# A change to a kernel

A Trainium2 kernel in raw Bass. Each change is traced through the code before it is run; then its result is given, and at the end why.

## The inputs

From the reference program:

~~~python
kernel_name = 'mk_adaln_ffn_d1_seqx_r4_36aad2'
~~~

The reference program's inputs, by name, type and shape:

~~~text
x: float32 [32, 64, 512]
itok_B_1_198: int32 [32]
L0_cond_weights: float32 [200, 64, 64]
L0_ffn_gate_W_packed: int32 [4096, 256]
L0_ffn_gate_scales: float32 [4096, 16]
L0_ffn_up_W_packed: int32 [4096, 256]
L0_ffn_up_scales: float32 [4096, 16]
L0_ffn_down_W_packed: int32 [512, 2048]
L0_ffn_down_scales: float32 [512, 128]
~~~

## The kernel

This version passes the check below. Parts that the changes do not touch are left out, as marked.

~~~python
from contextlib import ExitStack
import concourse.bass as bass
from concourse import mybir
F32 = mybir.dt.float32
F16 = mybir.dt.float16
I32 = mybir.dt.int32
U16 = mybir.dt.uint16
U32 = mybir.dt.uint32
ALU = mybir.AluOpType
ACT = mybir.ActivationFunctionType
AX = mybir.AxisListType
P = 128
G = 4
R = 32
N = 512
# ... lines 16 to 21 left out
EXP_BITS = 0x7F800000
CODE_MASK = 0x8E00
CODE_EXP = 14
GATE, UP, DOWN = range(3)
# ... lines 26 to 29 left out
X, V, Z = range(3)
BANK_OF = {1: V, 6: V, 7: V, 4: V, 2: X, 5: Z, 3: Z}
OPENS = (1, 2, 5)
C22, C11, C21, C12 = range(4)
QUAD_BANK = {C11: X, C21: V, C12: Z, C22: X}
# ... lines 35 to 38 left out
FIRST_ORDER = ((GATE, C11), "tile 0", (GATE, C21), "tile 1", (UP, C11), "turn", (UP, C21), "spread", (GATE, C12),
               (GATE, C22), (UP, C12), (UP, C22))
SECOND_ORDER = (0, 1, (GATE, C11), (GATE, C21), 2, (UP, C11), 3, (UP, C21), 4, (GATE, C12), 5, (GATE, C22), 6,
                (UP, C12), 7, (UP, C22))
PRODUCT = {key: n for n, key in enumerate(k for k in UNIT_ORDER if type(k) is tuple)}
FIRST_PRODUCT = {key: n for n, key in enumerate(k for k in FIRST_ORDER if type(k) is tuple)}
SUM = {key: n for n, key in enumerate((C11, C22, C12))}
COPY = {key: n for n, key in enumerate((1, 6, 7))}
KEPT_AT = {1: 0, 6: 1, 7: 2}
QUAD_AT = {C11: 0, C12: 1, C22: 2}
QUAD = {key: n for n, key in enumerate((C11, C22, C21, C12))}
FIRST_QUAD = {key: n for n, key in enumerate((C11, C21, C12, C22))}
# ... lines 51 to 56 stand in the diff
    SAMPLES, _, D = cond_w.shape
    MLP = gate_q.shape[0]
    TOK = B * D
    TT = TOK // P
    KC = H // P
    PAIRS = MLP // (2 * P)
    UNITS = 2 * PAIRS
    HP = R // 2
    SCALES = MLP * H // R // P
    LOADS = 2 * G
    assert C == 64 and D == 64 and TT == 2 * TILES and KC == 4 and H == N
    ctx = ExitStack()
    with ctx:
        def sb(name, shape, dt):
            return ctx.enter_context(nc.sbuf_tensor(name, shape, dt))
        def sem(name):
            return ctx.enter_context(nc.semaphore(name))
        acc = sb("acc", [P, TT, H], F32)
        hidden = sb("hidden", [P, 2, OPERANDS, 2, 2, N], F16)
        w_hi = sb("w_hi", [P, 2, 2, OPERANDS, 2, P], F16)
        w_lo = sb("w_lo", [P, 2, 2, OPERANDS, 2, P], F16)
        w_down = sb("w_down", [P, 2, 3, 2, H], F16)
        split = sb("split", [P, 2, 2, QUADS, N], F16)
        packed = sb("packed", [P, 3, N], I32)
        scales = sb("scales", [P, 3, 32], F32)
        scale_now = sb("scale_now", [P, 3, 32], F32)
        shifted = sb("shifted", [P, 2, N], I32)
# ... lines 84 to 89 left out
        h_full = sb("h_full", [P, KC, 2 * N], F32)
        w_max = sb("w_max", [P, 3], F32)
        w_top = sb("w_top", [P, 3], F32)
        w_factor = sb("w_factor", [P, 3], F32)
        h_max = sb("h_max", [P, 2, TILES // 2 + 1], F32)
        h_most = sb("h_most", [P, 2], F32)
        behind = sb("behind", [P, P], I32)
        identity = sb("identity", [P, P], F32)
        ones = sb("ones", [3, P], F32)
        w_largest = sb("w_largest", [3, 1], F32)
        w_diagonal = sb("w_diagonal", [3, 3], F32)
        h_largest = sb("h_largest", [1, 2], F32)
        h_top = sb("h_top", [P, 2], F32)
# ... lines 103 to 106 left out
        down_unit = sb("down_unit", [P, 2], F32)
# ... lines 108 to 110 left out
        who_first = sb("who_first", [1, B], I32)
        held_first = sb("held_first", [1, B], I32)
        held_full = sb("held_full", [1, B], F32)
        chan = sb("chan", [P, TT], I32)
        row = sb("row", [P, TT], U32)
        bank = ctx.enter_context(nc.psum_tensor("bank", [P, 8, N], F32))
        all_scales = hidden[:, 1].rearrange("p o s k t -> p (o s k t)")[:, 0:2 * 3 * (SCALES + 1)].bitcast(
            F32).rearrange("p (k s) -> p k s", k=3)
        mix = split[:, 0, 1].rearrange("p q t -> p (q t)").bitcast(F32).rearrange("p (t d) -> p t d", d=D)
        raw = [h_full, hidden[:, 1, T4:].rearrange("p o s k t -> p (o s k t)").bitcast(F32).rearrange(
# ... lines 121 to 126 stand in the diff
        def both_banks(n):
            return bank[:, 2 * BANK_OF[n]:2 * BANK_OF[n] + 2, :]
        def quad_bank(kind, q):
            return bank[:, 2 * QUAD_BANK[q] + kind, :]
        def half_bank(n, b):
# ... lines 132 to 137 stand in the diff
        chan_made = sem("chan_made")
        who_held = sem("who_held")
        who_spread = sem("who_spread")
        row_made = sem("row_made")
        scales_loaded = [sem(f"scales_loaded{k}") for k in range(3)]
        least_set = sem("least_set")
        w_max_done = sem("w_max_done")
        behind_made = sem("behind_made")
        identity_made = sem("identity_made")
        w_max_turned = sem("w_max_turned")
        w_largest_done = sem("w_largest_done")
        w_diagonal_done = sem("w_diagonal_done")
        w_top_done = sem("w_top_done")
        w_power_done = sem("w_power_done")
        w_factor_done = sem("w_factor_done")
        h_ready = sem("h_ready")
        h_full_done = sem("h_full_done")
# ... lines 155 to 159 left out
        h_power_done = sem("h_power_done")
# ... lines 161 to 169 left out
        mix_gathered = [sem(f"mix_gathered{k}") for k in range(TT)]
# ... lines 171 to 182 left out
        tile_done = sem("tile_done")
# ... lines 184 to 189 left out
        acc_done = sem("acc_done")
        stored = sem("stored")
        x_tok = x.rearrange("(t b) c h -> t (b c) h", b=2)
        out_tok = out.rearrange("(t b) c h -> t (b c) h", b=2)
# ... lines 194 to 211 left out
        def col(i, kind, c):
            return w_col[:, piece(i, kind, c) % 4, :]
# ... lines 214 to 220 left out
        def operand_half(j, lo, which):
            if which == B12:
                return spare[(2 if j else 0) if not lo else (0 if j else 1)]
            return hidden[:, j, which, lo]
        def load_x(engine, k):
            tiles = slice(k * 2, k * 2 + 2)
            engine.dma_start(acc[:, tiles, :], x_tok[tiles].rearrange("t p h -> p t h")).then_inc(x_loaded[k], 16)
        def load_packed(engine, i, kind):
            words, scale = ((gate_q, gate_s), (up_q, up_s), (down_q, down_s))[kind]
            run = 2 if kind == DOWN else KC
            for g in range(G):
                to = slice(g * R, (g + 1) * R)
# ... lines 233 to 235 left out
                else:
                    w_from = words[i * 2 * P:(i + 1) * 2 * P, g * KC * HP:(g + 1) * KC * HP]
                    s_from = scale[i * 2 * P:(i + 1) * 2 * P, g * KC:(g + 1) * KC]
                engine.dma_start(packed[to, kind, :].rearrange("r (b w) -> r b w", w=run * HP),
                                 w_from.rearrange("(b r) w -> r b w", r=R)).then_inc(packed_loaded[kind], 16)
                engine.dma_start(scales[to, kind, :].rearrange("r (b k) -> r b k", k=run),
                                 s_from.rearrange("(b r) k -> r b k", r=R)).then_inc(packed_loaded[kind], 16)
# ... lines 243 to 250 left out
        def _(sp):
            sp.dma_start(who_first[:, :], itok.rearrange("(o b) -> o b", o=1)).then_inc(who_first_loaded, 16)
            def load(i, kind):
                if i:
                    sp.wait_ge(shift_done, 6 * (i - 1) + 2 * kind + 2)
                    sp.wait_ge(scale_done, 3 * (i - 1) + kind + 1)
                load_packed(nc.sync, i, kind)
            def load_scales(kind):
                sp.dma_start(all_scales[:, kind, 0:SCALES],
                             (gate_s, up_s, down_s)[kind].rearrange("(p n) k -> p (n k)", p=P)
                             ).then_inc(scales_loaded[kind], 16)
            load_x(nc.sync, 2)
# ... lines 263 to 272 stand in the diff
            load_packed(nc.sync, 0, UP)
            for k in (5, 6, 7):
                load_x(nc.sync, k)
            load_packed(nc.sync, 0, DOWN)
# ... lines 277 to 286 stand in the diff
                nc.gpsimd.iota(chan[b * C:(b + 1) * C, :], [[0, TT]], base=0,
# ... lines 288 to 294 stand in the diff
                    in_=cond_w.rearrange("s c d -> (s c) d"),
                    in_offset=bass.IndirectOffsetOnAxis(ap=row[:, t:t + 1], axis=0)
                ).then_inc(gathered, 16)
            def scale(i, kind, c):
                pool.wait_ge(codes_done, 3 * i + kind + 1)
                pool.wait_ge(scale_done, 3 * i + kind + 1)
                if piece(i, kind, c) >= 2:
                    pool.wait_ge(w_col_done, piece(i, kind, c) - 1)
                nc.gpsimd.tensor_tensor(
                    w_row[:, c, :].rearrange("p (b i t) -> p t b i", t=2, i=HP),
                    codes[:, :, c * 256:(c + 1) * 256].bitcast(F16).rearrange("p t (b i) -> p t b i", i=HP),
                    scale_now[:, kind, c * 16:(c + 1) * 16].unsqueeze(1).unsqueeze(3).to_broadcast([P, 2, 16, HP]),
                    ALU.mult).then_inc(w_row_done, 1)
            def sums(i, kind):
                a1, a2 = (col(i, kind, c).rearrange("p (a k r) -> p k a r", k=KC, r=R) for c in range(2))
                s = [w_sum[:, n].rearrange("p k (a r) -> p k a r", r=R) for n in range(4)]
                done = 4 * (2 * (i - 1) + kind)
                pool.wait_ge(w_col_done, piece(i, kind, 1) + 1)
                if done:
                    pool.wait_ge(w_hi_done, half(i, GATE, 3) if kind == UP else half(i - 1, UP, 3))
                    pool.wait_ge(w_lo_done, half(i, GATE, 3) if kind == UP else half(i - 1, UP, 3))
                nc.gpsimd.tensor_tensor(s[0], a2[:, 0:2], a2[:, 2:4], ALU.add).then_inc(w_sum_done, 1)
                nc.gpsimd.tensor_tensor(s[2], a1[:, 0:2], a2[:, 0:2], ALU.subtract).then_inc(w_sum_done, 1)
                pool.wait_ge(w_sum_done, done + 1)
# ... lines 319 to 332 stand in the diff
                        lo[:, FIRST21:FIRST22 + 1].rearrange("p o k (a r) -> p (o k) a r", r=R), a2,
                        hi[:, FIRST21:FIRST22 + 1].rearrange("p o k (a r) -> p (o k) a r", r=R),
                        ALU.subtract).then_inc(w_lo_done, 1)
                    return
                pool.wait_ge(w_hi_done, half(i, kind, 3))
                pool.wait_ge(w_sum_done, 4 * (2 * (i - 1) + kind) + 4)
                nc.gpsimd.tensor_tensor(lo[:, S1:S4 + 1], w_sum[:, :], hi[:, S1:S4 + 1],
                                        ALU.subtract).then_inc(w_lo_done, 1)
                nc.gpsimd.tensor_tensor(
                    lo[:, A22].rearrange("p k (a r) -> p k a r", r=R), a2[:, 2:4],
                    hi[:, A22].rearrange("p k (a r) -> p k a r", r=R), ALU.subtract).then_inc(w_lo_done, 1)
            def down_lo(i, c):
                pool.wait_ge(w_hi_done, half(i, DOWN, c + 1))
                nc.gpsimd.tensor_tensor(
                    w_down[:, i % 2, 1, :, c * 256:(c + 1) * 256].rearrange("p k (b r) -> p k b r", r=R),
                    col(i, DOWN, c).rearrange("p (b k r) -> p k b r", k=2, r=R),
                    w_down[:, i % 2, 0, :, c * 256:(c + 1) * 256].rearrange("p k (b r) -> p k b r", r=R),
                    ALU.subtract).then_inc(w_lo_done, 1)
            def hidden_lo(j, which):
                pool.wait_ge(h_hi_done[j], operand(which))
                if j and which == B12:
                    pool.wait_ge(product_done, products_before(1))
                nc.gpsimd.tensor_tensor(operand_half(j, 1, which), scaled_of(j, which), operand_half(j, 0, which),
                                        ALU.subtract).then_inc(h_lo_done[j], 1)
# ... lines 357 to 364 stand in the diff
                    scale(0, DOWN, 0)
                    scale(0, DOWN, 1)
                    hidden_lo(0, B12)
                    hidden_lo(0, B22)
                    scale(1, GATE, 0)
                    scale(1, GATE, 1)
                    down_lo(0, 0)
                    down_lo(0, 1)
                elif u == 1:
                    sums(1, GATE)
                    hidden_lo(1, B12)
                    hidden_lo(1, B22)
                    hidden_lo(0, T1)
# ... lines 378 to 386 stand in the diff
                    scale(1, DOWN, 1)
                    down_lo(1, 0)
                    down_lo(1, 1)
                elif i < PAIRS and u % 2 == 0:
                    scale(i, GATE, 0)
                    scale(i, GATE, 1)
                    if u == 2:
                        for which in (T1, T2, T3, T4):
# ... lines 395 to 407 stand in the diff
                    down_lo(i, 0)
                    down_lo(i, 1)
        @block.scalar
        def _(act):
            def keep_half(j, n, b):
                act.wait_ge(h_ready, TILES * j + 2 * n + b + 1)
                t = 2 * n if j else H_ORDER[2 * n]
                nc.scalar.activation(
                    raw[j][:, :, t * P:(t + 2) * P].rearrange("p k (i b d) -> p k i b d", i=2, b=2)[:, :, :, b],
                    half_bank(n, b), ACT.Copy).then_inc(h_full_done, 1)
# ... lines 418 to 430 left out
            def weights_hi(i, kind, stage):
                hi = w_hi[:, i % 2, kind]
                if stage == 3:
                    act.wait_ge(w_sum_done, 4 * (2 * (i - 1) + kind) + 4)
                    nc.scalar.activation(hi[:, S1:S4 + 1], w_sum[:, :], ACT.Copy).then_inc(w_hi_done, 1)
                    return
                act.wait_ge(w_col_done, piece(i, kind, stage - 1) + 1)
                if i >= 2:
                    act.wait_ge(product_done, products_before(2 * (i - 1)))
                a = col(i, kind, stage - 1).rearrange("p (a k r) -> p k a r", k=KC, r=R)
                if stage == 1 or i == 0:
                    first_block = A11 if stage == 1 else FIRST21
                    nc.scalar.activation(hi[:, first_block:first_block + 2].rearrange("p o k (a r) -> p (o k) a r", r=R), a,
                                         ACT.Copy).then_inc(w_hi_done, 1)
                else:
                    nc.scalar.activation(hi[:, A22].rearrange("p k (a r) -> p k a r", r=R), a[:, 2:4],
                                         ACT.Copy).then_inc(w_hi_done, 1)
            def down_hi(i, c):
                act.wait_ge(w_col_done, piece(i, DOWN, c) + 1)
                if i >= 2:
                    act.wait_ge(tile_done, TILES * 2 * (i - 1))
                to = (slice(None), i % 2, 0, slice(None), slice(c * 256, (c + 1) * 256))
                nc.scalar.activation(
                    w_down[to].rearrange("p k (b r) -> p k b r", r=R),
                    col(i, DOWN, c).rearrange("p (b k r) -> p k b r", k=2, r=R), ACT.Copy).then_inc(w_hi_done, 1)
                act.wait_ge(w_hi_done, half(i, DOWN, c + 1))
                nc.scalar.activation(w_down[:, i % 2, 2, :, c * 256:(c + 1) * 256], w_down[to], ACT.Copy,
# ... lines 458 to 462 left out
            def gelu(u, q):
                unit = gate_unit[:, u % 2:u % 2 + 1]
                if u < 2 or q == C21:
# ... lines 466 to 468 left out
                    to = first[:, :] if q == C21 else part[:, GATE, QUAD_AT[q], :]
                    nc.scalar.activation(to, quad_bank(GATE, q), ACT.Gelu_apprx_tanh, scale=unit).then_inc(gelu_done, 1)
# ... lines 471 to 474 left out
            def inter_hi(u, q):
                act.wait_ge(inter_done, quad(u, q))
                if u >= 2:
                    act.wait_ge(tile_done, TILES * (u - 1))
                source = first[:, :] if q == C21 else part[:, GATE, QUAD_AT[q], :]
                nc.scalar.activation(split[:, 0, u % 2, q, :], source, ACT.Copy,
# ... lines 481 to 492 left out
            weights_hi(0, GATE, 1)
            keep_half(0, 3, 0)
            keep_half(0, 3, 1)
            weights_hi(0, GATE, 2)
# ... lines 497 to 503 left out
            weights_hi(0, UP, 1)
            weights_hi(0, UP, 2)
# ... lines 506 to 526 left out
            weights_hi(1, GATE, 1)
            weights_hi(1, GATE, 2)
# ... lines 529 to 535 left out
            weights_hi(1, GATE, 3)
# ... lines 537 to 540 left out
            weights_hi(1, UP, 1)
            inter_hi(1, C21)
            weights_hi(1, UP, 2)
            gelu(1, C12)
            weights_hi(1, UP, 3)
# ... lines 546 to 548 left out
            for u in range(2, UNITS):
                i = u // 2 + 1
                more = i < PAIRS
                even = u % 2 == 0
# ... lines 553 to 558 left out
                if u == 3:
                    weights_hi(i, GATE, 3)
                if more and not even:
                    weights_hi(i, UP, 1)
                if u > 2:
                    keep_product(u, 6)
                inter_hi(u, C11)
                if u == 2:
                    down_hi(1, 1)
                if more and not even:
                    weights_hi(i, UP, 2)
                keep_product(u, 7)
# ... lines 571 to 579 stand in the diff
                    hidden_hi(1, T3)
# ... lines 581 to 595 stand in the diff
        def _(dve):
            nc.vector.memset(ones[:, :], 1.0).then_inc(identity_made, 1)
            dve.wait_ge(who_first_loaded, 16)
            nc.vector.tensor_scalar(held_first[:, :], who_first[:, :], 0.0, float(SAMPLES - 1), ALU.max,
                                    ALU.min).then_inc(who_first_held, 1)
            nc.vector.tensor_scalar(held_full[:, :], who_first[:, :], 0.0, float(SAMPLES - 1), ALU.max,
                                    ALU.min).then_inc(who_held, 1)
            dve.wait_ge(chan_made, 2)
            dve.wait_ge(who_spread, 1)
            for b in range(2):
                side = slice(b * C, (b + 1) * C)
                nc.vector.scalar_tensor_tensor(row[side, :], held_ps[side, :].rearrange("p (t b) -> p b t", b=2)[:, b],
                                               float(C), chan[side, :], ALU.mult, ALU.add).then_inc(row_made, 1)
            nc.vector.memset(all_scales[:, :, SCALES:], LEAST).then_inc(least_set, 1)
            nc.vector.memset(h_max[:, :, TILES // 2:], LEAST).then_inc(least_set, 1)
            dve.wait_ge(behind_made, 1)
            nc.vector.tensor_scalar(identity[:, :], behind[:, :], 0.0, None, ALU.is_equal).then_inc(identity_made, 1)
            def shift(i, kind, t):
                dve.wait_ge(packed_loaded[kind], (i + 1) * (16 * LOADS))
                if i or kind:
                    dve.wait_ge(codes_done, 3 * i + kind)
                source = packed[:, kind, :]
                if kind != DOWN:
                    source = source.rearrange("p (a c w) -> p c a w", a=G, c=2)
                    to = shifted[:, t, :].rearrange("p (c a w) -> p c a w", a=G, c=2)
                else:
                    to = shifted[:, t, :]
                nc.vector.tensor_scalar(to, source, 28 - 4 * t, 3, ALU.logical_shift_left,
                                        ALU.arith_shift_right).then_inc(shift_done, 1)
# ... lines 625 to 631 left out
            def scale_units(i, kind):
                source = scales[:, kind, :]
                if kind != DOWN:
                    source = source.rearrange("p (a c k) -> p c a k", a=G, c=2)
                    to = scale_now[:, kind, :].rearrange("p (c a k) -> p c a k", a=G, c=2)
                else:
                    to = scale_now[:, kind, :]
                nc.vector.tensor_scalar(to, source, w_factor[:, kind:kind + 1], None, ALU.mult).then_inc(scale_done, 1)
            def scale(i, kind, c):
                dve.wait_ge(codes_done, 3 * i + kind + 1)
                dve.wait_ge(scale_done, 3 * i + kind + 1)
                nc.vector.tensor_tensor(
# ... lines 644 to 646 left out
                    ALU.mult).then_inc(w_row_done, 1)
            def turn(i, kind, c):
                n = piece(i, kind, c)
                dve.wait_ge(w_row_done, n + 1)
                if kind == DOWN:
                    dve.wait_ge(w_lo_done, half(i, GATE, last_stage(i)))
                elif kind == UP and i:
                    dve.wait_ge(w_lo_done, half(i - 1, DOWN, c + 1))
                elif i:
                    dve.wait_ge(w_lo_done, half(i - 1, UP, last_stage(i - 1)))
                if kind == DOWN:
                    source, to = w_row[:, c, :], w_col[:, n % 4, :]
                else:
                    source = w_row[:, c, :].rearrange("p (a r k) -> p a k r", k=KC, r=R)
                    to = w_col[:, n % 4, :].rearrange("p (a k r) -> p a k r", k=KC, r=R)
                nc.vector.transpose(to, source).then_inc(w_col_done, 1)
            def largest_h(j, k):
                dve.wait_ge(h_full_done, TILES * j + 2 * k + 2)
                t = 2 * k if j else H_ORDER[2 * k]
                nc.vector.tensor_reduce(h_max[:, j, k:k + 1], raw[j][:, :, t * P:(t + 2) * P],
                                        AX.XY, ALU.max, apply_absolute_value=True).then_inc(h_max_done, 1)
            def most_h(j):
                dve.wait_ge(h_max_done, TILES // 2 * (j + 1))
                nc.vector.tensor_reduce(h_most[:, j:j + 1], h_max[:, j, :], AX.X, ALU.max).then_inc(h_most_done, 1)
# ... lines 671 to 678 stand in the diff
                nc.vector.tensor_scalar(to.bitcast(I32), top.bitcast(I32), -1.0,
                                        float((254 + exp) << 23), ALU.mult, ALU.add).then_inc(done, 1)
# ... lines 681 to 687 stand in the diff
                nc.vector.tensor_scalar(h_square[:, one], h_top[:, one], h_top[:, one],
                                        2.0 ** -(INTER_EXP + DOWN_EXP), ALU.mult, ALU.mult).then_inc(h_square_done, 1)
                dve.wait_ge(h_factor_done, j + 1)
                nc.vector.scalar_tensor_tensor(
                    inter_unit[:, one], h_factor[:, one],
                    LO_UP * 2.0 ** (INTER_EXP - 2 * (H_EXP + W_EXP) - CODE_EXP), w_factor[:, 0:1], ALU.mult, ALU.mult)
                nc.vector.tensor_scalar(h_negative[:, one], h_factor[:, one], -1.0, None, ALU.mult).then_inc(h_negative_done, 1)
                dve.wait_ge(h_square_done, j + 1)
                nc.vector.tensor_tensor(down_unit[:, one], h_square[:, one], w_product[:, :],
                                        ALU.mult).then_inc(units_ready, 1)
            def difference_of(j, which):
                one = slice(j, j + 1)
                b11, b12, b21, b22 = (raw_of(j, b) for b in (B11, B12, B21, B22))
                t1, t2, t3, t4 = (difference(t) for t in (T1, T2, T3, T4))
                if which == T1:
# ... lines 703 to 706 left out
                    nc.vector.scalar_tensor_tensor(t1, b11, h_negative[:, one], b12, ALU.mult, ALU.add).then_inc(t_done[j], 1)
                elif which == T2:
                    dve.wait_ge(t_done[j], 1)
                    nc.vector.tensor_tensor(t2, b22, t1, ALU.subtract).then_inc(t_done[j], 1)
                elif which == T3:
                    dve.wait_ge(t_done[j], 2)
                    nc.vector.scalar_tensor_tensor(t3, b11, h_negative[:, one], t2, ALU.mult, ALU.add).then_inc(t_done[j], 1)
                else:
                    dve.wait_ge(t_done[j], 2)
                    nc.vector.scalar_tensor_tensor(t4, b21, h_factor[:, one], t2, ALU.mult, ALU.subtract).then_inc(t_done[j], 1)
            def hidden_lo(j, which):
                dve.wait_ge(h_hi_done[j], operand(which))
                nc.vector.scalar_tensor_tensor(
                    operand_half(j, 1, which), raw_of(j, which), h_factor[:, j:j + 1], operand_half(j, 0, which),
                    ALU.mult, ALU.subtract).then_inc(h_early_lo_done[j], 1)
            def sum_of(u, q):
# ... lines 723 to 726 left out
                nc.vector.tensor_tensor(whole, both_banks(n), whole, ALU.add).then_inc(sum_done, 1)
            def inter(u, q):
# ... lines 729 to 737 left out
                nc.vector.scalar_tensor_tensor(gate, gate, unit, up, ALU.mult, ALU.mult).then_inc(inter_done, 1)
            def inter_lo(u, q):
                dve.wait_ge(inter_hi_done, quad(u, q))
                source = first[:, :] if q == C21 else part[:, GATE, QUAD_AT[q], :]
                nc.vector.scalar_tensor_tensor(split[:, 1, u % 2, q, :], split[:, 0, u % 2, q, :], -LO_UP, source,
                                               ALU.mult, ALU.add).then_inc(inter_lo_done, 1)
            def add_down(u, k):
                dve.wait_ge(tile_done, TILES * u + k + 1)
                tile = acc[:, u % 2 * TILES + k, :]
                nc.vector.scalar_tensor_tensor(tile, down_bank(k), down_unit[:, u % 2:u % 2 + 1], tile,
                                               ALU.mult, ALU.add).then_inc(acc_done, 1)
            dve.wait_ge(least_set, 2)
            for kind in (GATE, UP, DOWN):
                dve.wait_ge(scales_loaded[kind], 16)
# ... lines 752 to 772 stand in the diff
            turn(0, GATE, 0)
            largest_h(0, 2)
            largest_h(0, 3)
            most_h(0)
            scale(0, GATE, 1)
            turn(0, GATE, 1)
            h_across(0)
            shift(0, UP, 0)
            shift(0, UP, 1)
            h_units(0)
# ... lines 783 to 787 left out
            turn(0, UP, 0)
            scale(0, UP, 1)
            turn(0, UP, 1)
            largest_h(1, 0)
            shift(0, DOWN, 0)
            shift(0, DOWN, 1)
            mask(0, DOWN)
            scale_units(0, DOWN)
            largest_h(1, 1)
            shift(1, GATE, 0)
            shift(1, GATE, 1)
            largest_h(1, 2)
            turn(0, DOWN, 0)
            turn(0, DOWN, 1)
            mask(1, GATE)
            scale_units(1, GATE)
            largest_h(1, 3)
# ... lines 805 to 813 left out
            turn(1, GATE, 0)
            turn(1, GATE, 1)
# ... lines 816 to 821 left out
            add_down(0, 0)
            shift(1, UP, 0)
            add_down(0, 1)
            shift(1, UP, 1)
            mask(1, UP)
            scale_units(1, UP)
            add_down(0, 2)
            difference_of(0, T3)
            inter(1, C11)
            add_down(0, 3)
            inter_lo(1, C11)
            difference_of(0, T4)
            turn(1, UP, 0)
            inter(1, C21)
            add_down(0, 4)
            inter_lo(1, C21)
            add_down(0, 5)
            turn(1, UP, 1)
            shift(1, DOWN, 0)
            shift(1, DOWN, 1)
            mask(1, DOWN)
            scale_units(1, DOWN)
            add_down(0, 6)
# ... lines 845 to 847 left out
            add_down(0, 7)
            inter(1, C22)
            inter_lo(1, C22)
            for u in range(2, UNITS):
                i = u // 2 + 1
                more = i < PAIRS
                even = u % 2 == 0
                add_down(u - 1, 0)
                if u == 2:
                    difference_of(1, T2)
                if more and even:
                    shift(i, GATE, 0)
                elif more:
                    turn(i, UP, 0)
                if u == 2:
                    turn(1, DOWN, 0)
                sum_of(u, C11)
                add_down(u - 1, 1)
                if u == 2:
                    turn(1, DOWN, 1)
                if more and even:
                    shift(i, GATE, 1)
# ... lines 870 to 872 left out
                if more and even:
                    mask(i, GATE)
                    scale_units(i, GATE)
                elif more:
                    turn(i, UP, 1)
                add_down(u - 1, 2)
                inter_lo(u, C11)
                if u == 2:
                    difference_of(1, T4)
                if more and even:
                    shift(i, UP, 0)
                elif more:
                    shift(i, DOWN, 0)
                    shift(i, DOWN, 1)
                add_down(u - 1, 3)
                if more and not even:
# ... lines 889 to 910 stand in the diff
                inter(u, C12)
                if more and not even:
# ... lines 913 to 925 stand in the diff
                                 stop=True).then_inc(done, 1)
            def hidden_tile(j, n, t, i):
                for kc in range(KC):
                    if j == 1 and n == 1 and i == 0 and kc == 2:
                        spread(h_largest[:, 0:1], 1, h_largest_done, 1, h_top_done)
                    for b in range(2):
                        side, tile = slice(b * C, (b + 1) * C), j * TILES + t + i
                        made = nc.tensor.matmul(
                            half_bank(n, b)[:, kc, i],
                            acc[side, tile, :].rearrange("p (m k) -> p k m", k=KC)[:, kc],
                            mix[side, tile, :], start=True, stop=True)
                        if kc == KC - 1 and i == 1:
                            made.then_inc(h_ready, 1)
            def second_tile(n, i):
                pe.wait_ge(h_full_done, 2 * n + 2)
                pe.wait_ge(x_loaded[TILES // 2 + n], 16)
                pe.wait_ge(mix_gathered[TILES + 2 * n + i], 16)
                hidden_tile(1, n, 2 * n, i)
            def thrice(ps, terms, opens):
                for n, (a_hi, a_lo, b_hi, b_lo, b_hi_for_lo) in enumerate(terms):
                    nc.tensor.matmul(ps, a_hi, b_hi, start=(opens and n == 0), stop=False, skip_group_check=True)
                    nc.tensor.matmul(ps, a_hi, b_lo, start=False, stop=False, skip_group_check=True)
                    made = nc.tensor.matmul(ps, a_lo, b_hi_for_lo, start=False, stop=(n == len(terms) - 1),
                                            skip_group_check=True)
                return made
            def multiply(u, kind, n):
# ... lines 952 to 955 left out
                elif n in (2, 5) and u == 2:
                    pe.wait_ge(gelu_done if kind == GATE else inter_done, quad(1, C22 if n == 2 else C12))
                elif n in (2, 5):
                    pe.wait_ge(sum_done, summed(u - 1, C11 if n == 2 else C12))
                elif n in (6, 7, 4):
# ... lines 961 to 967 left out
                thrice(product_bank(kind, n),
                       [(w_hi[:, i % 2, kind, a, kc], w_lo[:, i % 2, kind, a, kc],
                         hidden[:, j, b, 0, kc], hidden[:, j, b, 1, kc], hidden[:, j, b, 0, kc])
                        for kc in range(2)], n in OPENS).then_inc(product_done, 1)
            def multiply_first(j, kind, q):
                if j == 0 and q != C22:
                    pe.wait_ge(h_full_done, TILES + 2 * QUAD_BANK[q] + kind + 1)
# ... lines 975 to 984 left out
                thrice(quad_bank(kind, q),
                       [(w_hi[:, 0, kind, a, kc], w_lo[:, 0, kind, a, kc], operand_half(j, 0, b)[:, kc],
                         operand_half(j, 1, b)[:, kc], operand_half(j, 0, b)[:, kc])
                        for a, b in TERMS[q] for kc in range(2)], True).then_inc(product_done, 1)
            def down(u, k):
                i = u // 2
                if u % 2 == 0 and k == 0:
                    pe.wait_ge(w_lo_done, half(i, DOWN, 2))
                    pe.wait_ge(w_small_done, 2 * i + 2)
                quads = (C11, C21) if k < 4 else (C12, C22)
                if k % 4 == 0:
                    for q in quads:
                        pe.wait_ge(inter_lo_done, quad(u, q))
                if u == 0 and k < 2:
                    pe.wait_ge(h_power_done, 2)
# ... lines 1000 to 1027 stand in the diff
            turn_max(h_most[:, 0:1], 1, h_most_done, 1, h_most_turned)
            second_tile(1, 0)
            second_tile(1, 1)
            second_tile(2, 0)
            second_tile(2, 1)
            for what in FIRST_ORDER:
                if type(what) is tuple:
                    multiply_first(0, *what)
                elif what == "turn":
                    pe.wait_ge(h_full_done, 2 * TILES)
                    turn_max(h_most[:, 1:2], 1, h_most_done, 2, h_most_turned)
                elif what == "spread":
                    spread(h_largest[:, 1:2], 1, h_largest_done, 2, h_top_done)
                else:
                    pe.wait_ge(h_power_done, 1)
# ... lines 1043 to 1048 left out
            for u in range(2, UNITS):
# ... lines 1050 to 1054 left out
            for k in range(TILES):
                down(UNITS - 1, k)
# ... lines 1057 to 1067 left out
        args.append(nc.dram_tensor(name, a.shape, mybir.dt.from_np(a.dtype), kind="ExternalInput").ap())
# ... lines 1069 to 1071 left out
~~~

## The check

Each version is built for the chip and then run in the instruction-level simulator with its race detector on. The run must end, and the outputs must be finite and agree with the reference within bounds. A version can fail by a data race, a semaphore race, a deadlock, NaN or inf, wrong values, a read of memory that it has not written, or a refusal by the build. The simulator fills memory that was never written with NaN and refuses most reads of bytes that still belong to an earlier tile.

## Change 1, to the kernel above

~~~diff
--- before.py
+++ after.py
@@ -51,6 +51,7 @@
 SPLIT = {key: n for n, key in enumerate((B11, B21, B12, B22, T1, T2, T3, T4))}
 LATE = {key: n for n, key in enumerate((B12, B22, T1, T2, T3, T4))}
 H_ORDER = (4, 5, 0, 1, 6, 7, 2, 3)
+HALVES = (slice(0, 256), slice(256, 512))
 DIRECT, PRODUCTS, SUMS, QUADS, TILES, OPERANDS = 8, 14, 3, 4, 8, 7
 def build(nc, x, itok, cond_w, gate_q, gate_s, up_q, up_s, down_q, down_s, out):
     B, C, H = x.shape
@@ -121,6 +122,7 @@
             "p (k t) -> p k t", k=KC)]
         spare = [part[:, UP, n, :].bitcast(F16).rearrange("p (k t) -> p k t", k=2) for n in range(3)]
         rows_ps, all_ps = bank[:, 7, 0:P], bank[:, 7, P:P + 3]
+        w_rows_ps, w_all_ps = bank[:, 0, 0:P], bank[:, 0, P:P + 3]
         held_ps = bank[:, 7, 2 * P:2 * P + B]
         def product_bank(kind, n):
             return bank[:, 2 * BANK_OF[n] + kind, :]
@@ -132,6 +134,8 @@
             return bank[:, 2 * n + b, :].rearrange("p (k i d) -> p k i d", k=KC, i=2)
         def down_bank(k):
             return bank[:, 6 + k % 2, :]
+        def last_bank(n):
+            return product_bank((GATE, UP)[n], 2)[:, 0:256]
         x_loaded = [sem(f"x_loaded{k}") for k in range(TT // 2)]
         who_first_loaded = sem("who_first_loaded")
         who_first_held = sem("who_first_held")
@@ -263,10 +267,11 @@
             sp.wait_ge(who_first_held, 1)
             for b in (8, 10):
                 load_mix(sp, nc.sync, b)
+            load_x(nc.sync, 0)
             load_scales(GATE)
             load_scales(UP)
+            load_x(nc.sync, 3)
             load_scales(DOWN)
-            load_x(nc.sync, 3)
             load_x(nc.sync, 1)
             load_packed(nc.sync, 0, GATE)
             load_x(nc.sync, 4)
@@ -277,10 +282,13 @@
             for i in range(1, PAIRS):
                 for kind in (GATE, UP, DOWN):
                     load(i, kind)
-            for t in range(TT):
+            for t in range(TT - 1):
                 sp.wait_ge(acc_done, TILES * (UNITS - 2) + t + 1)
                 sp.dma_start(out_tok[t], acc[:, t, :]).then_inc(stored, 16)
-            sp.wait_ge(stored, 16 * TT)
+            for n, half_of in enumerate(HALVES):
+                sp.wait_ge(acc_done, TILES * UNITS + n)
+                sp.dma_start(out_tok[TT - 1][:, half_of], acc[:, TT - 1, half_of]).then_inc(stored, 16)
+            sp.wait_ge(stored, 16 * (TT + 1))
         @block.gpsimd
         def _(pool):
             for b in range(2):
@@ -288,7 +296,6 @@
                                channel_multiplier=1).then_inc(chan_made, 1)
             pool.wait_ge(chan_made, 2)
             nc.gpsimd.iota(behind[:, :], [[1, P]], base=0, channel_multiplier=-1).then_inc(behind_made, 1)
-            load_x(nc.gpsimd, 0)
             def gather(t, gathered):
                 pool.indirect_dma_start(
                     out=mix[:, t, :], out_offset=None,
@@ -319,14 +326,17 @@
                 nc.gpsimd.tensor_tensor(s[1], s[0], a1[:, 0:2], ALU.subtract).then_inc(w_sum_done, 1)
                 pool.wait_ge(w_sum_done, done + 3)
                 nc.gpsimd.tensor_tensor(s[3], a1[:, 2:4], s[1], ALU.subtract).then_inc(w_sum_done, 1)
-            def weights_lo(i, kind):
+            def first_lo(i, kind):
                 hi, lo = w_hi[:, i % 2, kind], w_lo[:, i % 2, kind]
-                a1, a2 = (col(i, kind, c).rearrange("p (a k r) -> p k a r", k=KC, r=R) for c in range(2))
+                a1 = col(i, kind, 0).rearrange("p (a k r) -> p k a r", k=KC, r=R)
                 pool.wait_ge(w_hi_done, half(i, kind, 1))
                 nc.gpsimd.tensor_tensor(
                     lo[:, A11:A12 + 1].rearrange("p o k (a r) -> p (o k) a r", r=R), a1,
                     hi[:, A11:A12 + 1].rearrange("p o k (a r) -> p (o k) a r", r=R),
                     ALU.subtract).then_inc(w_lo_done, 1)
+            def weights_lo(i, kind):
+                hi, lo = w_hi[:, i % 2, kind], w_lo[:, i % 2, kind]
+                a2 = col(i, kind, 1).rearrange("p (a k r) -> p k a r", k=KC, r=R)
                 if i == 0:
                     pool.wait_ge(w_hi_done, half(i, kind, 2))
                     nc.gpsimd.tensor_tensor(
@@ -357,8 +367,9 @@
             pool.wait_ge(row_made, 2)
             for t in (0, 1, 2, 3) + tuple(range(TILES, TT)):
                 gather(t, mix_gathered[t])
-            weights_lo(0, GATE)
-            weights_lo(0, UP)
+            for kind in (GATE, UP):
+                first_lo(0, kind)
+                weights_lo(0, kind)
             for u in range(UNITS):
                 i = u // 2 + 1
                 if u == 0:
@@ -378,9 +389,11 @@
                     hidden_lo(0, T2)
                     scale(1, UP, 0)
                     scale(1, UP, 1)
+                    first_lo(1, GATE)
                     weights_lo(1, GATE)
                     hidden_lo(0, T3)
                     hidden_lo(0, T4)
+                    first_lo(1, UP)
                     sums(1, UP)
                     weights_lo(1, UP)
                     scale(1, DOWN, 0)
@@ -395,13 +408,16 @@
                             hidden_lo(1, which)
                     sums(i, GATE)
                     if u > 2:
+                        first_lo(i, GATE)
                         weights_lo(i, GATE)
                     scale(i, UP, 0)
                     scale(i, UP, 1)
                     if u == 2:
+                        first_lo(i, GATE)
                         weights_lo(i, GATE)
                 elif i < PAIRS:
                     sums(i, UP)
+                    first_lo(i, UP)
                     weights_lo(i, UP)
                     scale(i, DOWN, 0)
                     scale(i, DOWN, 1)
@@ -571,9 +587,9 @@
                 if u == 2:
                     hidden_hi(1, T1)
                     hidden_hi(1, T2)
-                if more and even:
+                if more and even and u > 2:
                     weights_hi(i, GATE, 1)
-                elif more:
+                elif more and not even:
                     weights_hi(i, UP, 3)
                 gelu(u, C22)
                 if u == 2:
@@ -581,15 +597,19 @@
                     hidden_hi(1, T4)
                 inter_hi(u, C22)
                 gelu(u, C21)
-                if more and even:
+                if u == 2:
+                    weights_hi(i, GATE, 1)
+                elif more and even:
                     weights_hi(i, GATE, 2)
                 elif more:
                     down_hi(i, 0)
                 inter_hi(u, C21)
                 gelu(u, C12)
-                if more and even and u > 2:
+                if u == 2:
+                    weights_hi(i, GATE, 2)
+                elif more and even:
                     weights_hi(i, GATE, 3)
-                elif more and not even:
+                elif more:
                     down_hi(i, 1)
                 inter_hi(u, C12)
         @block.vector
@@ -671,8 +691,8 @@
             def h_across(j):
                 dve.wait_ge(h_most_turned, j + 1)
                 nc.vector.tensor_reduce(h_largest[:, j:j + 1], rows_ps[0:1], AX.X, ALU.max).then_inc(h_largest_done, 1)
-            def power(top, n, done, count):
-                nc.vector.tensor_scalar(top.bitcast(I32), all_ps[:, 0:n].bitcast(I32), EXP_BITS, None,
+            def power(top, spread_ps, done, count):
+                nc.vector.tensor_scalar(top.bitcast(I32), spread_ps.bitcast(I32), EXP_BITS, None,
                                         ALU.bitwise_and).then_inc(done, 1)
                 dve.wait_ge(done, count)
             def inverse(to, top, exp, done):
@@ -681,7 +701,7 @@
             def h_units(j):
                 one = slice(j, j + 1)
                 dve.wait_ge(h_top_done, j + 1)
-                power(h_top[:, one], 1, h_power_done, j + 1)
+                power(h_top[:, one], all_ps[:, 0:1], h_power_done, j + 1)
                 inverse(h_factor[:, one], h_top[:, one], H_EXP, h_factor_done)
                 nc.vector.tensor_scalar(gate_unit[:, one], h_top[:, one], w_top[:, 0:1], 2.0 ** -(H_EXP + W_EXP),
                                         ALU.mult, ALU.mult)
@@ -752,21 +772,21 @@
                 nc.vector.tensor_reduce(w_max[:, kind:kind + 1], all_scales[:, kind, :], AX.X, ALU.max,
                                         apply_absolute_value=True).then_inc(w_max_done, 1)
             largest_h(0, 0)
+            largest_h(0, 1)
             dve.wait_ge(w_max_turned, 1)
-            nc.vector.tensor_reduce(w_largest[:, :], rows_ps[0:3], AX.X, ALU.max).then_inc(w_largest_done, 1)
+            nc.vector.tensor_reduce(w_largest[:, :], w_rows_ps[0:3], AX.X, ALU.max).then_inc(w_largest_done, 1)
             dve.wait_ge(w_largest_done, 1)
             nc.vector.tensor_scalar(w_diagonal[:, :], identity[0:3, 0:3], w_largest[:, :], None,
                                     ALU.mult).then_inc(w_diagonal_done, 1)
-            largest_h(0, 1)
+            shift(0, GATE, 0)
+            shift(0, GATE, 1)
             dve.wait_ge(w_top_done, 1)
-            power(w_top[:, :], 3, w_power_done, 1)
+            power(w_top[:, :], w_all_ps, w_power_done, 1)
             for kind, exp in ((GATE, W_EXP), (UP, W_EXP), (DOWN, DOWN_EXP)):
                 inverse(w_factor[:, kind:kind + 1], w_top[:, kind:kind + 1], exp + CODE_EXP, w_factor_done)
             nc.vector.tensor_scalar(w_product[:, :], w_top[:, 0:1], w_top[:, 1:2], w_top[:, 2:3],
                                     ALU.mult, ALU.mult)
             dve.wait_ge(w_factor_done, 3)
-            shift(0, GATE, 0)
-            shift(0, GATE, 1)
             mask(0, GATE)
             scale_units(0, GATE)
             scale(0, GATE, 0)
@@ -889,22 +909,30 @@
                     mask(i, DOWN)
                     scale_units(i, DOWN)
                 sum_of(u, C22)
-                if more and even:
+                if more and even and u > 2:
                     turn(i, GATE, 0)
                 add_down(u - 1, 4)
+                if u == 2:
+                    add_down(u - 1, 5)
                 inter(u, C22)
-                if more and even:
+                if u == 2:
+                    turn(i, GATE, 0)
+                elif more and even:
                     turn(i, GATE, 1)
                 inter_lo(u, C22)
                 inter(u, C21)
-                add_down(u - 1, 5)
+                add_down(u - 1, 6 if u == 2 else 5)
                 if more and not even:
                     turn(i, DOWN, 0)
                 inter_lo(u, C21)
-                if more and even:
+                if more and even and u > 2:
                     shift(i, UP, 1)
                 sum_of(u, C12)
-                add_down(u - 1, 6)
+                if u == 2:
+                    turn(i, GATE, 1)
+                    shift(i, UP, 1)
+                else:
+                    add_down(u - 1, 6)
                 if more and even:
                     mask(i, UP)
                     scale_units(i, UP)
@@ -913,13 +941,18 @@
                     turn(i, DOWN, 1)
                 add_down(u - 1, 7)
                 inter_lo(u, C12)
-            for k in range(TILES):
+            for k in range(TILES - 1):
                 add_down(UNITS - 1, k)
+            for n, half_of in enumerate(HALVES):
+                dve.wait_ge(tile_done, TILES * UNITS + n)
+                last = acc[:, TT - 1, half_of]
+                nc.vector.scalar_tensor_tensor(last, last_bank(n), down_unit[:, 1:2], last,
+                                               ALU.mult, ALU.add).then_inc(acc_done, 1)
         @block.tensor
         def _(pe):
-            def turn_max(maxima, n, made, count, turned):
+            def turn_max(maxima, n, made, count, turned, to=rows_ps):
                 pe.wait_ge(made, count)
-                nc.tensor.matmul(rows_ps[0:n], maxima, identity[:, :], start=True, stop=True).then_inc(turned, 1)
+                nc.tensor.matmul(to[0:n], maxima, identity[:, :], start=True, stop=True).then_inc(turned, 1)
             def spread(top, n, made, count, done, to=None):
                 pe.wait_ge(made, count)
                 nc.tensor.matmul(all_ps[:, 0:n] if to is None else to, ones[0:n, :], top, start=True,
@@ -1000,28 +1033,31 @@
                 if TILES * u + k >= 2:
                     pe.wait_ge(acc_done, TILES * u + k - 1)
                 tokens = slice(k % 4 * P, (k % 4 + 1) * P)
-                thrice(down_bank(k),
-                       [(split[:, 0, u % 2, q, tokens], split[:, 1, u % 2, q, tokens],
-                         w_down[:, i % 2, 0, c], w_down[:, i % 2, 1, c], w_down[:, i % 2, 2, c])
-                        for c, q in enumerate(quads)], True).then_inc(tile_done, 1)
+                last = u == UNITS - 1 and k == TILES - 1
+                for n, part_of in enumerate(HALVES if last else (slice(None),)):
+                    thrice(last_bank(n) if last else down_bank(k),
+                           [(split[:, 0, u % 2, q, tokens], split[:, 1, u % 2, q, tokens],
+                             w_down[:, i % 2, 0, c, part_of], w_down[:, i % 2, 1, c, part_of],
+                             w_down[:, i % 2, 2, c, part_of])
+                            for c, q in enumerate(quads)], True).then_inc(tile_done, 1)
             pe.wait_ge(identity_made, 1)
             spread(held_full[:, :], 1, who_held, 1, who_spread, held_ps)
             pe.wait_ge(identity_made, 2)
             for n in range(TILES // 2):
                 for i in range(2):
                     t = H_ORDER[2 * n] + i
-                    if n == 2 and i == 0:
-                        turn_max(w_max[:, :], 3, w_max_done, 3, w_max_turned)
-                    if n == 2 and i == 1:
-                        spread(w_diagonal[:, :], 3, w_diagonal_done, 1, w_top_done)
+                    if n == 3 and i == 0:
+                        pe.wait_ge(h_full_done, 2)
+                        turn_max(w_max[:, :], 3, w_max_done, 3, w_max_turned, w_rows_ps)
+                    if n == 3 and i == 1:
+                        spread(w_diagonal[:, :], 3, w_diagonal_done, 1, w_top_done, w_all_ps)
                     pe.wait_ge(x_loaded[t // 2], 16)
                     if t < 4:
                         pe.wait_ge(mix_gathered[t], 16)
                     else:
                         pe.wait_ge(mix_loaded[t - 4], 16 * 2)
-                    if n == 3:
-                        pe.wait_ge(w_power_done, 1)
                     hidden_tile(0, n, H_ORDER[2 * n], i)
+            pe.wait_ge(w_power_done, 1)
             second_tile(0, 0)
             second_tile(0, 1)
             pe.wait_ge(h_full_done, TILES)
~~~

### Trace

1. The hunks in order:
   - `HALVES`: two column slices.
   - `w_rows_ps`, `w_all_ps`: bank 0, columns 0..127 and 128..130.
   - `last_bank(n)`: columns 0..255 of the two X banks.
   - SP loads: `load_x(0)` moves from Pool to SP; x tiles of `load_x(3)` load before the DOWN scales.
   - SP stores: 15 full tiles, then two half tiles; final `stored` wait 16*(TT+1).
   - Pool: `weights_lo` is split into `first_lo` and the rest; `first_lo(1, UP)` now precedes `sums(1, UP)`.
   - ACT, u == 2: stages 1 and 2 of `weights_hi(2, GATE)` come later.
   - DVE: `power` takes its PSUM source; startup order of `largest_h(0, 1)` and `shift(0, GATE)`; u == 2 order of turns, adds and a shift; last add in two halves.
   - PE: the weight maximum turn and spread move to n == 3 and bank 0; the `w_power_done` wait goes after the loop; the last `down` is split.

2. Is bank 0 free for the weight maxima? `half_bank(0, b)` is banks 0 and 1, so the first pair of tiles lands there. PE takes `pe.wait_ge(h_full_done, 2)` before `turn_max(..., w_rows_ps)`. `second_tile(0, ..)` uses the same count, 2, for these banks' release, and `largest_h(0, 0)` uses 2 for their kept data. The first `keep_half` calls are left out, but the two retained consumers fix the meaning. ACT has left bank 0 by then.

3. Order inside bank 0:
   - PE writes the rows and increments `w_max_turned`.
   - DVE waits 1, reduces `w_rows_ps[0:3]`, waits `w_largest_done`, makes the diagonal.
   - PE waits `w_diagonal_done` 1 and writes `w_all_ps`.
   - DVE waits `w_top_done` and `power` reads it.
   - PE waits `w_power_done` 1 before `second_tile(0, 0)` rewrites bank 0.

   No PE write overlaps a DVE read there. The Trainium skill's PSUM page makes a same-bank overlap of two engines an error even at different columns; meanwhile PE's hidden tiles for n = 3 go to banks 6 and 7, so the rule is met.

4. Does dropping the `w_power_done` wait ahead of n = 3 expose bank 7? That bank formerly held the weight rows, which have moved. `held_ps` is still in bank 7 and is read by DVE for `row`. For n = 1 PE waits `mix_gathered[0]` and `[1]`; the gathers follow `pool.wait_ge(row_made, 2)`, and both increments come from the reads of `held_ps`. So the n = 3 write is after them. The later `turn_max(h_most...)` into `rows_ps` waits `h_most_done`, behind `largest_h(0, 3)`, hence behind `keep_half(0, 3, ..)`.

5. Startup deadlock? DVE waits at `largest_h(0, 1)` for `h_full_done` 4, before consuming `w_max_turned`. PE has issued n = 1 and n = 2 before the turn, and neither waits for DVE's weight chain. At n = 3, i = 1 PE waits for the diagonal, which needs only the turn. DVE then does `shift(0, GATE, ..)`, waiting `packed_loaded[GATE]` 128 (16 * 8); SP issues those loads with no wait for i = 0. Then `w_top_done` is already on its way. ACT may sit in `weights_hi(0, GATE, 1)` before `keep_half(0, 3, 0)`; that needs DVE's `turn(0, GATE, 0)`, which needs `power` but no n = 3 tile, since `largest_h(0, 2)` comes after the turn. No cycle.

6. Load order. Tiles are consumed as 4,5 / 0,1 / 6,7 / 2,3, so `x_loaded` indices 2, 0, 3, 1. Each has its own semaphore at 16, so the queue move alters no count. SP's preceding wait is `who_first_held`, made early by DVE.

7. Pool split. `weights_lo` now names only `hi`, `lo`, `a2`; its remaining printed lines use `a2` in both the i == 0 and later branches. `first_lo` has `a1`. Every call is paired, GATE before UP before DOWN, so `w_lo_done` numbering stays.
   - For `first_lo(1, UP)` ahead of `sums(1, UP)`: sums waits `half(1, GATE, 3)`, whose increments precede the new one on Pool, so the earlier reads of `w_sum` are finished.
   - It needs ACT's `weights_hi(1, UP, 1)`, which needs `turn(1, UP, 0)`, which needs `half(0, DOWN, 1)` from `down_lo(0, 0)`, issued in u == 0. Stage 3, which needs the sums, comes after on ACT. It closes.

8. u == 2, i = 2. Are the now unconditional `weights_hi(2, ..)` and `turn(2, ..)` in range? `if u == 3: weights_hi(i, GATE, 3)` is likewise unconditional at i = 2, so a third pair exists in the passing kernel.

9. u == 2 dependencies, ACT against DVE:
   - DVE: sum C22, adds 4 and 5, inter C22, turn GATE 0, inter_lo C22, inter C21, add 6, inter_lo C21, sum C12, turn GATE 1, shift UP 1, mask UP, then inter C12, add 7, inter_lo C12.
   - ACT: gelu C22, T3/T4 halves, inter_hi C22, gelu C21, stage 1, inter_hi C21, gelu C12, stage 2, inter_hi C12.

   Stage 1 waits turn GATE 0, which needs only gelu C22 before it on ACT. inter_lo C21 waits inter_hi C21, after stage 1. gelu C12 follows sum C12. Stage 2 waits turn GATE 1, which follows that sum. inter C12 follows gelu C12. Nothing waits backwards.

10. Turns and Pool. `piece(2, GATE, 0)` is 12; Pool's scale waits `w_col_done` 11, given by `turn(1, DOWN, 0)` earlier in u == 2. The turn waits `half(1, UP, 3)`, produced by Pool in u == 1. Pool's `sums(2, GATE)` waits both turns, then scales UP after `mask(2, UP)`, which follows on DVE. Its `first_lo(2, GATE)` waits stage 1; stage 3 stays at u == 3. Shift order GATE 0, GATE 1, UP 0, UP 1 is kept.

11. Earlier adds in u == 2. Is `add_down(1, 5)` too early? `down(1, 5)` waits `acc_done` 8 + 5 - 1 = 12, met by add 3; `down(1, 6)` waits 13, met by add 4. The exact `UNIT_ORDER` is left out. The printed multiply waits for u == 2 name unit-1 gelu or inter counts, already passed on DVE; the waits of products 6, 7, 4 are left out. No printed line makes PE wait for unit 2's later DVE work.

12. Last tile. `BANK_OF[2]` is X = 0, so the halves use banks 0 and 1. At k = 4 PE waits `inter_lo_done` for C12 and C22 of the last unit; the later of these comes after that unit's sums on DVE, so the X readers are done. ACT's printed late PSUM reads concern V banks or precede those inters. k = 6 uses bank 6, apart from both.

13. Counts at the tail. With U units, `tile_done` reaches 8U - 1 after k = 6, then 8U and 8U + 1. DVE waits 8U + n and reads bank n while PE may write bank 1 only: different banks. `acc_done` is 8U - 1 after k = 6, so SP's t = 14 wait, 8U - 16 + 15, matches; halves wait 8U and 8U + 1. `stored` gets 15 * 16 + 32 = 272 = 16 * 17. The columns 0..255 and 256..511 cover tile 15 once; `down_unit[:, 1:2]` fits odd unit U - 1.

14. Operands. The half product is [P, 256] fp32 within one bank; `w_down[..., c, part_of]` gives 256 columns, and `True` opens each bank. The DVE add has one PSUM and one SBUF tensor. `power` gets [P, 3] or [P, 1], matching its output.

15. No fault found. The riskiest new access is the use of bank 0 for the weight maxima, closed by `pe.wait_ge(h_full_done, 2)` and by `pe.wait_ge(w_power_done, 1)` ahead of `second_tile(0, 0)`. The residual doubt is the left-out unit order and ACT opening. The forecast is a pass.

Verdict before the run: it passes the check (chance of passing: 88 in 100).

### Result

The version passed the check.

## Why change 1 passed

A near version failed with a data race:

~~~text
PsumBankConflict: PSUM bank conflict (core 0): DVE READ(bank) and the earlier PE WRITE(bank) both use PSUM bank 7, partitions 0-31, and nothing orders them: the earlier instruction is PE instruction #4389 and engine DVE is only synchronized with PE instructions through #4383.
Prior Instruction I-10792 :  PE Matmult out=[dt.float32@bank_set+3840:[[4096, 128], [1, 256]]] in=[dt.float16@w_down_set+5888:[[6144, 128], [1, 256]], dt.float16@split_set+6528:[[8192, 128], [1, 128]]] start_tensor_calc=False stop_tensor_calc=True tile_size=(128, 128) tile_position=(0, 0)  update:S[tile_done]++1
[cut]
~~~

From that version to this one:

~~~diff
--- before.py
+++ after.py
@@ -135,4 +135,6 @@
         def down_bank(k):
             return bank[:, 6 + k % 2, :]
+        def last_bank(n):
+            return product_bank((GATE, UP)[n], 2)[:, 0:256]
         x_loaded = [sem(f"x_loaded{k}") for k in range(TT // 2)]
         who_first_loaded = sem("who_first_loaded")
@@ -945,5 +947,5 @@
                 dve.wait_ge(tile_done, TILES * UNITS + n)
                 last = acc[:, TT - 1, half_of]
-                nc.vector.scalar_tensor_tensor(last, down_bank(TILES - 1)[:, half_of], down_unit[:, 1:2], last,
+                nc.vector.scalar_tensor_tensor(last, last_bank(n), down_unit[:, 1:2], last,
                                                ALU.mult, ALU.add).then_inc(acc_done, 1)
         @block.tensor
@@ -1032,6 +1034,7 @@
                     pe.wait_ge(acc_done, TILES * u + k - 1)
                 tokens = slice(k % 4 * P, (k % 4 + 1) * P)
-                for part_of in HALVES if u == UNITS - 1 and k == TILES - 1 else (slice(0, D),):
-                    thrice(down_bank(k)[:, part_of],
+                last = u == UNITS - 1 and k == TILES - 1
+                for n, part_of in enumerate(HALVES if last else (slice(None),)):
+                    thrice(last_bank(n) if last else down_bank(k),
                            [(split[:, 0, u % 2, q, tokens], split[:, 1, u % 2, q, tokens],
                              w_down[:, i % 2, 0, c, part_of], w_down[:, i % 2, 1, c, part_of],
~~~

The likeliest break is the last token tile, now multiplied and added in two column halves. The add of each half on DVE waits `dve.wait_ge(tile_done, TILES * UNITS + n)`; for n = 0 that covers only the first half, so PE may still be writing the second half while DVE reads the first. They must then lie in different PSUM banks.

Here they do: `last_bank(n)` is `product_bank((GATE, UP)[n], 2)[:, 0:256]`, and `BANK_OF[2]` is X = 0, so the halves use banks 0 and 1. Earlier X data is consumed before: at k = 4 PE waits `inter_lo_done` for C12 and C22 of the last unit.

The near version took `down_bank(TILES - 1)[:, half_of]`: both halves in bank 7. Its other tiles also took `slice(0, D)`, 64 of the 512 columns, a separate fault that the message does not report. Its message reports the DVE read against the PE write at `bank_set+3840`, which is 7 * 512 + 256, the second half of bank 7. Columns were disjoint, yet the pair conflicts. The deciding rule is the Trainium skill's PSUM page: two engines on one bank and quadrant collide even at disjoint columns. The message applies the same rule. A chip run of either version is not run.

The trace in hindsight. The forecast was right. Steps 12 and 13 decided it: step 13 has DVE reading "bank n while PE may write bank 1 only", exactly what the near version lacked. Step 15 ranked the weight maxima in bank 0 as riskiest; the near run fails at the tail instead.

Step 5 is false in "no n = 3 tile": `power` waits `w_top_done`, whose spread is issued at `n == 3 and i == 1`, behind the i = 0 tile of n = 3. That tile waits only `x_loaded[1]` and `mix_gathered[2]`, so no cycle follows.

Steps 10 to 12 leaned partly on left-out numbering, unit order or ACT lines; the pass settles those doubts for the simulator.

To carry over. When one PSUM result is split so that an engine drains the first part while PE still writes the second, check that the parts lie in different banks, since disjoint columns of one bank still collide, and that earlier readers of the borrowed banks are waited for.
